# A change to a kernel

A Trainium2 kernel in raw Bass. Each change is traced through the code before it is run; then its result is given, and at the end why.

## The inputs

From the reference program:

~~~python
kernel_name = 'mk_decoder_postln_d1_seqx_r8_1d619e'
~~~

The reference program's inputs, by name, type and shape:

~~~text
x: float32 [4, 256, 128]
ctx_1024: float32 [4, 256, 128]
L0_attn_w_qkv: float32 [128, 384]
L0_attn_b_qkv: float32 [384]
L0_attn_w_out: float32 [128, 128]
L0_attn_b_out: float32 [128]
L0_xattn_Wq: float32 [128, 128]
L0_xattn_bq: float32 [128]
L0_xattn_Wk: float32 [128, 128]
L0_xattn_bk: float32 [128]
L0_xattn_Wv: float32 [128, 128]
L0_xattn_bv: float32 [128]
L0_xattn_Wo: float32 [128, 128]
L0_xattn_bo: float32 [128]
L0_ffn_router_w: float32 [16, 128]
L0_ffn_gate_up_w: float32 [16, 128, 256]
L0_ffn_down_w: float32 [16, 128, 128]
L0_ffn_shared_gate_w: float32 [256, 128]
L0_ffn_shared_up_w: float32 [256, 128]
L0_ffn_shared_down_w: float32 [128, 256]
~~~

## The kernel

This version passes the check below. Parts that the changes do not touch are left out, as marked.

~~~python
from contextlib import ExitStack
import numpy as np
import concourse.bass as bass
from concourse import mybir
F32 = mybir.dt.float32
F32R = mybir.dt.float32r
BF16 = mybir.dt.bfloat16
U32 = mybir.dt.uint32
ALU = mybir.AluOpType
ACT = mybir.ActivationFunctionType
AX = mybir.AxisListType
B, S, D, H, HD = 4, 256, 128, 16, 8
WINDOW = 128
HALF = WINDOW // 2
N_TOK = B * S
P = 128
NT = S // P
E, TOP_K, F = 16, 2, 128
NSH = 2
NE = E + NSH
EPS = 1e-5
SCALE = float(HD) ** -0.5
BAND = P + HALF
MASKED = -1e30
NJ = 2 * B
NPART = 3
KS_ROWS, KT_ROWS = 72, 75
AHEAD = 22
VW = 32
CH = S
CT = CH // P
NC = N_TOK // CH
PT_RING, W_RING = 8, 9
NS = 4
SPLIT0, SPLIT_STEP = 68, 4
POOL_OF_4 = 2
BAND_LAG = 1
W_AHEAD = 8
DOWN_LAG = 4
FULL_RING = 6
GU_CH = 2 * 2 * F
MOE0 = NJ * H
EARLY0, EARLY_STEP, EARLY = 105, 1, 23
LAST = MOE0 + NC * NE - EARLY + 12
BQ, BK, BV, XQ, XQS, XK, XKS, XV = range(8)
WQ, WQS, WK, WKS, WV, WO = range(6)
def is_local(j):
    return j < B
LOCAL_AT = {"q": -54, "q_hi": -51, "q_mid": -47, "k_stack": -42, "q_stack": -42, "v": -28, "neg_max": -6, "nm_turn": -4, "o_even": 14,
            "o_odd": 18, "norm0": 20, "norm1": 22, "o_turn": 24, "proj": 26, "ln": 27, "y_turn": 29}
CROSS_AT = {"k": -60, "k_hi": -57, "k_mid": -54, "k_stack": -46, "q": -34, "q_hi": -33, "q_mid": -32, "q_stack": -32, "v": -29,
            "neg_max": -7, "nm_turn": -6, "o_even": 13, "o_odd": 18, "norm0": 20, "norm1": 22, "o_turn": 24,
            "proj": 26, "ln": 28, "y_turn": 30, "route": 31, "gates": 33, "w_turn": 35}
LAST_AT = {"o_odd": 16, "norm0": 17, "norm1": 20, "o_turn": 21, "proj": 22, "ln": 25, "y_turn": 26, "route": 28,
           "gates": 36, "w_turn": 41}
MOVED = {("act", "cross", "o_even"): 1, ("act", "cross", "route"): 1, ("act", "last", "o_odd"): 1,
         ("act", "last", "q_hi"): -1, ("dve", "last", "gates"): -1, ("dve", "last", "ln"): -1,
         ("dve", "last", "norm1"): -1}
PV_LAG = 6
WARM = 16
def tasks_at(n, engine="pe"):
    out = []
    for j in range(NJ):
        at = {**(LOCAL_AT if is_local(j) else CROSS_AT), **(LAST_AT if j == NJ - 1 else {})}
        kind = "last" if j == NJ - 1 else "local" if is_local(j) else "cross"
        out += [(name, j) for name, d in at.items() if n == H * j + d + MOVED.get((engine, kind, name), 0)]
    return out
STEPS = range(-60, LAST)
A_TASKS = [t for n in STEPS for t in tasks_at(n) if t[0] in ("q", "k", "v", "nm_turn")]
K_ORDER = [j for n in STEPS for name, j in tasks_at(n) if name == ("q" if is_local(j) else "k")]
E_TASKS = [t for n in STEPS for t in tasks_at(n) if t[0] in ("norm0", "norm1", "o_turn", "proj", "y_turn", "route",
                                                             "w_turn")]
def unit_step(m):
    return EARLY0 + EARLY_STEP * m if m < EARLY else MOE0 + m - EARLY
def unit_at(n):
    found = [m for m in range(EARLY) if unit_step(m) == n] if n < MOE0 else [n - MOE0 + EARLY]
    return found[0] if found else None
def weigh_step(g):
    return 4 * g + PV_LAG if g < 4 * NJ - 1 else MOE0
def pool_bands(pair):
    return pair % 4 < POOL_OF_4
def bands_by_pool(pairs):
    return sum(pool_bands(pair) for pair in range(pairs))
TANH_LAST = 127
def expert_order(i):
    return (E + i) if i < NSH else i - NSH
def decoder_layer(nc, t, scratch_parts, scratch_w, out):
    ctx = ExitStack()
    with ctx:
        def sb(name, shape, dt=F32):
            return ctx.enter_context(nc.sbuf_tensor(name, shape, dt))
        def sem(name):
            return ctx.enter_context(nc.semaphore(name))
        def bank(name):
            return ctx.enter_context(nc.psum_tensor(name, [P, 512], F32))
        xT, ctxT = sb("xT", [P, N_TOK]), sb("ctxT", [P, N_TOK])
# ... lines 97 to 99 left out
        bias = sb("bias", [P, 8])
# ... lines 101 to 112 left out
        full = [sb("q_full", [P, S]), sb("k_full", [P, S])]
        rope = [sb("q_rope", [P, 2, S]), sb("k_rope", [P, 2, S])]
        rest = [sb("q_rest", [P, S]), sb("k_rest", [P, S])]
        parts = [sb("q_parts", [P, NPART, S], BF16), sb("k_parts", [P, NPART, S], BF16)]
        q_stack = [sb(f"q_stack{i}", [P, H, S], BF16) for i in range(NS)]
        k_stack = [sb(f"k_stack{i}", [P, H, S], BF16) for i in range(NS)]
        v_ones = [sb(f"v_ones{i}", [P, NT, H, VW]) for i in range(3)]
        row_max = [sb(f"row_max{i}", [P, NT, H]) for i in range(2)]
        nm_rest = sb("nm_rest", [P, 2, NT, H])
        nm = sb("nm", [P, NT, NPART, H], BF16)
        nm_t = sb("nm_t", [NPART * H, S], BF16)
        ones_t = sb("ones_t", [NPART, S], BF16)
        probs = sb("probs", [P, PT_RING, NT * S])
        oT = sb("oT", [P, 4, S])
        denom = sb("denom", [P, H])
# ... lines 128 to 159 left out
        ps_t = [bank("ps_t0"), bank("ps_t1")]
        ps_o = [bank("ps_o0"), bank("ps_o1")]
        ps_a, ps_e = bank("ps_a"), bank("ps_e")
        ld_first, ld_v, ld_cross, ld_tok = sem("ld_first"), sem("ld_v"), sem("ld_cross"), sem("ld_tok")
        masks_ready = sem("masks_ready")
        ld_gu, ld_route, ld_down = [sem("ld_gu0"), sem("ld_gu1")], sem("ld_route"), sem("ld_down")
        ones_made, ones_stacked, cols_fixed = sem("ones_made"), sem("ones_stacked"), sem("cols_fixed")
        res_ready = sem("res_ready")
        a_filled, e_filled = sem("a_filled"), sem("e_filled")
        roped = [sem("q_roped"), sem("k_roped")]
        full_ready = [sem("q_full_ready"), sem("k_full_ready")]
        hi_ready = [sem("q_hi"), sem("k_hi")]
        rest_ready = [sem("q_rest_ready"), sem("k_rest_ready")]
        mid_ready = [sem("q_mid_ready"), sem("k_mid_ready")]
        lo_ready = [sem("q_lo"), sem("k_lo")]
        scr_written = [sem("q_scr"), sem("k_scr")]
        stacked = [[sem(f"{x}_stacked{i}") for i in range(NS)] for x in "qk"]
        v_ready = sem("v_ready")
        s_scored, max_ready = sem("s_scored"), sem("max_ready")
        nm_ready, nm_turned = sem("nm_ready"), sem("nm_turned")
        nm_stacked = [sem(f"nm_stacked{i}") for i in range(2)]
        t_scored, exp_done = sem("t_scored"), sem("exp_done")
        banded = sem("banded")
        pv_done, o_out = sem("pv_done"), sem("o_out")
# ... lines 184 to 198 left out
        pool_step = sem("pool_step")
        def tok(b):
            return slice(b * S, (b + 1) * S)
        def a_turn(name, j):
            return A_TASKS.index((name, j))
        def e_turn(name, j):
            return E_TASKS.index((name, j))
        def turn_of(side, j):
            return K_ORDER.index(j) if side else j
        def sides_with_q(j):
            return (0, 1) if is_local(j) and j else (0,)
        def q_cols(j, kt):
            return (HALF * kt, BAND) if is_local(j) else (0, S)
        def routed(m):
            return (m // NE) * E + max(0, m % NE - NSH)
        def gu_bank(m):
            return ps_s[m % 2] if m < EARLY else (ps_t + ps_s)[(m - EARLY) % 4]
        def bank_before(m):
            before = [k for k in range(m) if gu_bank(k) is gu_bank(m)]
            return before[-1] if before else None
        def gate_up_of(m):
            return gu_bank(m)[:, 0:CH], gu_bank(m)[:, CH:2 * CH]
        def down_out(c):
            return (ps_a, ps_o[0], ps_o[1], ps_a)[c][:, 0:CT * D]
        def scratch_rows(j, side):
            flat = scratch_parts[j, side].rearrange("a p t -> (a p t)")
            return flat.rearrange("(r n) -> r n", n=H * S)
        block = ctx.enter_context(nc.Block())
        @block.sync
        def _(sp):
            sp.dma_start(w_attn[:, 0:2], t["w_attn"][:, 0:2]).then_inc(ld_first, 16)
            sp.dma_start(xT[:, tok(0)], t["xT"][:, tok(0)]).then_inc(ld_first, 16)
            sp.dma_start(bias[:], t["bias"]).then_inc(ld_first, 16)
            sp.dma_start(w_attn[:, 2:4], t["w_attn"][:, 2:4]).then_inc(ld_v, 16)
            sp.dma_start(xT[:, S:N_TOK], t["xT"][:, S:N_TOK]).then_inc(ld_tok, 16)
            sp.dma_start(x_tok[:], t["x"].rearrange("(n p) d -> p n d", p=P)).then_inc(ld_tok, 16)
            sp.dma_start(out_bias[:], t["out_bias"].partition_broadcast(P)).then_inc(ld_tok, 16)
            def write_parts(side, j):
                sp.wait_ge(lo_ready[side], turn_of(side, j) + 1)
                sp.wait_ge(mid_ready[side], turn_of(side, j) + 1)
                rows = scratch_rows(j, side)
                if side == 0:
                    dst = rows.rearrange("(a d) (h t) -> a (d h) t", a=NPART, h=H)
                    sp.dma_start(dst.rearrange("a p t -> p a t"), parts[side][:, :, :]).then_inc(scr_written[side], 16)
                else:
                    for b in range(NPART):
                        dst = rows.rearrange("(d b) (h t) -> b d h t", b=NPART, h=H)[b]
                        sp.dma_start(dst, parts[side][:, b, :]).then_inc(scr_written[side], 16)
            def read_stack(side, j):
                if j >= NS:
                    sp.wait_ge(t_scored, H * (j - NS + 1))
                rows = NPART * HD
                dst = (q_stack, k_stack)[side][j % NS][0:NPART * rows].rearrange("p h t -> p (h t)")
                src = scratch_rows(j, side)
                if side == 0:
                    sp.wait_ge(scr_written[0], 16 * (turn_of(0, j) + 1))
                    sp.dma_start(dst, src.unsqueeze(1).to_broadcast([rows, NPART, H * S])
                                 ).then_inc(stacked[0][j % NS], 16)
                else:
                    sp.wait_ge(scr_written[1], 16 * NPART * (turn_of(1, j) + 1))
                    for a in range(NPART):
                        sp.dma_start(dst[rows * a:rows * (a + 1)], src).then_inc(stacked[1][j % NS], 16)
            for n in STEPS:
                for name, j in tasks_at(n, "sp"):
                    if name == "q_mid":
                        if is_local(j):
                            write_parts(1, j)
                        write_parts(0, j)
                    if name == "k_mid":
                        write_parts(1, j)
                    if name == "k_stack":
                        read_stack(1, j)
                    if name == "q_stack":
                        read_stack(0, j)
                    if name == "q_stack" and j == 0:
                        sp.wait_ge(ones_made, 1)
                        for i in range(NS):
                            sp.dma_start(k_stack[i][KS_ROWS:KT_ROWS],
                                         ones_t[:, :].unsqueeze(1).to_broadcast([NPART, H, S])
                                         ).then_inc(ones_stacked, 16)
                    if name == "q_stack" and j == 1:
                        sp.dma_start(w_cross[:], t["w_cross"]).then_inc(ld_cross, 16)
                        sp.dma_start(ctxT[:], t["ctxT"]).then_inc(ld_cross, 16)
# ... lines 282 to 294 left out
                if unit is not None:
                    for m in (range(W_AHEAD) if unit == 0 else [unit + W_AHEAD - 1]):
# ... lines 297 to 301 left out
                        if r == 0:
                            sp.wait_ge(t_scored, H * (NJ - 3))
                        if r >= W_RING:
                            prev = r - W_RING
# ... lines 306 to 316 left out
        def _(pe):
            def first_scores(j, i):
                unit = H * j + i
                qt, pair = i // 8, i % 8
                k0, width = q_cols(j, qt)
                dst = ps_s[unit % 2]
                if i == 0:
                    pe.wait_ge(stacked[0][j % NS], 16 * (j // NS + 1))
                    pe.wait_ge(stacked[1][j % NS], 16 * NPART * (j // NS + 1))
                if unit >= 2:
                    pe.wait_ge(max_ready, unit - 1)
                if is_local(j):
                    if unit == 0:
                        pe.wait_ge(masks_ready, 3)
                    pe.matmul(dst[:, 0:2 * width],
                              ident_b[:, :],
                              band[:, qt * BAND:(qt + 1) * BAND].unsqueeze(1).to_broadcast([P, 2, BAND]),
                              start=True, stop=False, skip_group_check=True)
                for k in range(2):
                    h = 2 * pair + k
                    last = pe.matmul(dst[:, k * width:(k + 1) * width],
                                     q_stack[j % NS][0:KS_ROWS, h, qt * P:(qt + 1) * P],
                                     k_stack[j % NS][0:KS_ROWS, h, k0:k0 + width],
                                     start=not is_local(j), stop=True, skip_group_check=True)
                last.then_inc(s_scored, 1)
            def second_scores(j, h):
                unit = H * j + h
                dst = ps_t[unit % 2]
                if h == 0:
                    pe.wait_ge(nm_stacked[j % 2], 16 * (j // 2 + 1))
                    if j == 0:
                        pe.wait_ge(ones_stacked, 16 * NS)
                if unit >= 2:
                    pe.wait_ge(exp_done, unit - 1)
                width = q_cols(j, 0)[1]
                on_band = is_local(j) and not pool_bands(unit // 2)
                if on_band:
                    pe.matmul(dst[:, 0:NT * width], ident_b[:, :], band[:, :], start=True, stop=False,
                              skip_group_check=True)
                for kt in range(NT):
                    q0 = q_cols(j, kt)[0]
                    last = pe.matmul(dst[:, kt * width:(kt + 1) * width],
                                     k_stack[j % NS][0:KT_ROWS, h, kt * P:(kt + 1) * P],
                                     q_stack[j % NS][0:KT_ROWS, h, q0:q0 + width],
                                     start=not on_band, stop=True, skip_group_check=True)
                last.then_inc(t_scored, 1)
            def weigh_values(j, g):
                pe.wait_ge(exp_done, H * j + 4 * g + 4)
# ... lines 365 to 380 left out
            def turn_a(name, j):
                k = a_turn(name, j)
                if k:
                    last, i = A_TASKS[k - 1]
                    if last == "q" and is_local(i):
                        pe.wait_ge(full_ready[0], i + 1)
                        pe.wait_ge(full_ready[1], turn_of(1, i) + 1)
                    elif last == "q":
                        pe.wait_ge(roped[0], i - B + 1)
# ... lines 390 to 413 left out
            def task(name, j):
                b = j % B
                if name in ("q", "k"):
                    turn_a(name, j)
                    if is_local(j):
                        if j == 0:
                            pe.wait_ge(ld_first, 48)
                        if j == 1:
                            pe.wait_ge(ld_tok, 48)
                        pairs = [(w_attn[:, 0, :], xT), (w_attn[:, 1, :], xT)]
                    elif name == "q":
                        pe.wait_ge(yT_ready, b + 1)
                        pairs = [(w_cross[:, WQ, :], y1T), (w_cross[:, WQS, :], y1T)]
                    else:
                        pe.wait_ge(ld_cross, 64)
                        pairs = [(w_cross[:, WK, :], ctxT), (w_cross[:, WKS, :], ctxT)]
                    for k, (w, src) in enumerate(pairs):
                        dst = ps_o[0][:, 0:S] if k and j == 0 else ps_a[:, k * S:(k + 1) * S]
                        last = pe.matmul(dst, w, src[:, tok(b)], start=True, stop=True)
                    last.then_inc(a_filled, 1)
                elif name == "v":
                    turn_a(name, j)
                    if j == 0:
                        pe.wait_ge(ld_v, 16)
                    src, w = (xT, w_attn[:, 2, :]) if is_local(j) else (ctxT, w_cross[:, WV, :])
                    for kt in range(NT):
                        at = b * S + kt * P
                        last = pe.matmul(ps_a[:, kt * D:(kt + 1) * D], src[:, at:at + P], w, start=True, stop=True)
                    last.then_inc(a_filled, 1)
                elif name == "nm_turn":
                    turn_a(name, j)
                    pe.wait_ge(nm_ready, j + 1)
                    for qt in range(NT):
                        last = pe.transpose(ps_a[0:NPART * H, :].bitcast(BF16)[:, qt * P:(qt + 1) * P],
                                            nm[:, qt].rearrange("p a h -> p (a h)"), ident_b[:, :])
                    last.then_inc(a_filled, 1)
                elif name in ("norm0", "norm1"):
                    turn_e(name, j)
# ... lines 452 to 524 left out
            def turn_down(c):
                pe.wait_ge(down_out_T, c + 1)
                for k in range(CT):
                    last = pe.transpose(down_out(c)[:, k * P:(k + 1) * P], downT[:, k * P:(k + 1) * P], ident[:, :])
                last.then_inc(down_turned, 1)
            def keep_warm(products):
                pe.wait_ge(masks_ready, 3)
                for _ in range(products):
                    pe.matmul(ps_t[0][:, 0:NT * BAND], ident_b[:, :], band[:, :], start=True, stop=True,
                              skip_group_check=True)
# ... lines 535 to 557 left out
        def _(dve):
            chain = [0]
            def link(ins):
                chain[0] += 1
                ins.then_inc(dve_step, 1)
                dve.wait_ge(dve_step, chain[0])
            dve.memset(ones_t[:], 1.0).then_inc(ones_made, 1)
            dve.wait_ge(a_filled, 1)
            dve.tensor_scalar(full[1][:, :], ps_o[0][:, 0:S], bias[:, BK:BK + 1], None,
                              ALU.add).then_inc(full_ready[1], 1)
            dve.wait_ge(full_ready[1], 1)
            dve.tensor_copy(parts[1][:, 0, :], full[1][:, :]).then_inc(hi_ready[1], 1)
            dve.wait_ge(hi_ready[1], 1)
            dve.tensor_tensor(rest[1][:, :], full[1][:, :], parts[1][:, 0, :], ALU.subtract).then_inc(rest_ready[1], 1)
            dve.wait_ge(rest_ready[1], 1)
            dve.tensor_copy(parts[1][:, 1, :], rest[1][:, :]).then_inc(mid_ready[1], 1)
            dve.wait_ge(mid_ready[1], 1)
            dve.tensor_tensor(parts[1][:, 2, :], rest[1][:, :], parts[1][:, 1, :],
                              ALU.subtract).then_inc(lo_ready[1], 1)
            def maxima(j, i):
                unit = H * j + i
                qt, pair = i // 8, i % 8
                width = q_cols(j, 0)[1]
                dve.wait_ge(s_scored, unit + 1)
                if i == 0 and j >= 2:
                    dve.wait_ge(nm_ready, j - 1)
                dve.tensor_reduce(row_max[j % 2][:, qt, 2 * pair:2 * pair + 2],
                                  ps_s[unit % 2][:, 0:2 * width].rearrange("p (k w) -> p k w", k=2),
                                  AX.X, ALU.max).then_inc(max_ready, 1)
            def rope_side(side, j):
                b0 = (XQ, XK)[side]
                if side == 1:
                    dve.wait_ge(a_filled, a_turn("k", j) + 1)
                else:
                    dve.wait_ge(a_filled, a_turn("q", j) + 1)
                if j > B:
                    dve.wait_ge(full_ready[side], turn_of(side, j - 1) + 1)
                if j == B:
                    dve.wait_ge(ld_cross, 64)
                dve.scalar_tensor_tensor(rope[side][:, 0, :], ps_a[:, 0:S], bias[:, b0:b0 + 1], cos_t[:, :],
                                         ALU.add, ALU.mult)
                dve.scalar_tensor_tensor(rope[side][:, 1, :], ps_a[:, S:2 * S], bias[:, b0 + 1:b0 + 2], sin_t[:, :],
                                         ALU.add, ALU.mult).then_inc(roped[side], 1)
            def layer_norm_stats(src, st, mv, ve, tiles, ready):
                for k in range(tiles):
                    last = dve.bn_stats(st[:, k, :], src[:, k, :])
                link(last)
                for k in range(tiles):
                    last = dve.bn_aggr(mv[:, k, :], st[:, k, :])
                link(last)
                dve.tensor_scalar(ve[:, :], mv[:, :, 1], EPS, None, ALU.add).then_inc(ready, 1)
            def task(name, j):
                b = j % B
# ... lines 611 to 614 left out
                if name == "neg_max":
                    dve.wait_ge(max_ready, H * (j + 1))
                    if j >= 1:
                        dve.wait_ge(a_filled, a_turn("nm_turn", j - 1) + 1)
                    m = row_max[j % 2]
                    link(dve.tensor_scalar(nm[:, :, 0, :], m[:, :, :], -1.0, None, ALU.mult))
# ... lines 621 to 623 left out
                    dve.tensor_tensor(nm[:, :, 2, :], nm_rest[:, 0], nm[:, :, 1, :],
                                      ALU.subtract).then_inc(nm_ready, 1)
                if name in ("norm0", "norm1"):
                    qt = int(name[-1])
# ... lines 628 to 654 left out
                if name == "y_turn" and not is_local(j):
                    dve.wait_ge(yT_ready, j + 1)
                    dve.tensor_tensor(y2T_lo[:, tok(b)], ps_e[:, 0:S], y2T_hi[:, tok(b)].bitcast(F32),
                                      ALU.subtract).then_inc(y2_split, 1)
                if name == "route":
                    dve.wait_ge(e_filled, e_turn(name, j) + 1)
# ... lines 661 to 671 left out
                if name == "gates":
# ... lines 673 to 684 left out
                    link(last)
                    dve.tensor_tensor(w_full[:, :, :], w_full[:, :, :], pick[:, :, :], ALU.add).then_inc(w_ready, 1)
            def hidden(m):
                e = expert_order(m % NE)
# ... lines 689 to 702 left out
            def last_norm_stats(c):
                dve.wait_ge(down_turned, c + 1)
                if c:
                    dve.wait_ge(y3_ready, c)
                link(dve.tensor_tensor(z3[:, :, :].rearrange("p n d -> p (n d)"), down_out(c),
                                       y2[:, CT * c:CT * (c + 1), :].rearrange("p n d -> p (n d)"), ALU.add))
                layer_norm_stats(z3, stats3, mean_var3, var_eps3, CT, var3_ready)
            def last_norm(c):
                dve.wait_ge(rstd3_ready, c + 1)
                if c:
                    dve.wait_ge(stored, 16 * c)
                for k in range(CT):
                    last = dve.tensor_scalar(y3[:, k, :], z3[:, k, :], mean_var3[:, k, 0:1], rstd3[:, k:k + 1],
                                             ALU.subtract, ALU.mult)
                last.then_inc(y3_ready, 1)
# ... lines 718 to 729 left out
                        last_norm(c)
        @block.scalar
        def _(act):
            def exponentials(j, h):
                unit = H * j + h
                width = NT * q_cols(j, 0)[1]
                act.wait_ge(t_scored, unit + 1)
                if unit >= PT_RING:
                    act.wait_ge(pv_done, (unit - PT_RING) // 4 + 1)
                act.activation(probs[:, unit % PT_RING, 0:width], ps_t[unit % 2][:, 0:width], ACT.Exp,
                               scale=SCALE).then_inc(exp_done, 1)
            def hi_part(side, j):
                k = turn_of(side, j)
                act.wait_ge(full_ready[side], k + 1)
                if k:
                    act.wait_ge(scr_written[side], (16, 16 * NPART)[side] * k)
                act.activation(parts[side][:, 0, :], full[side][:, :], ACT.Copy).then_inc(hi_ready[side], 1)
            def mid_part(side, j):
                act.wait_ge(rest_ready[side], turn_of(side, j) + 1)
                act.activation(parts[side][:, 1, :], rest[side][:, :], ACT.Copy).then_inc(mid_ready[side], 1)
            def task(name, j):
                b = j % B
                if name == "q" and is_local(j):
                    act.wait_ge(a_filled, a_turn(name, j) + 1)
                    for side in ((0, 1) if j else (0,)):
                        if j:
                            act.wait_ge(rest_ready[side], turn_of(side, j))
                        ins = act.activation(full[side][:, :], ps_a[:, side * S:(side + 1) * S], ACT.Identity,
                                             bias=bias[:, BQ + side:BQ + side + 1])
                        ins.then_inc(full_ready[side], 1)
                if name == "q_hi":
                    for side in sides_with_q(j):
                        hi_part(side, j)
                if name == "k_hi":
                    hi_part(1, j)
                if name == "q_mid":
                    for side in sides_with_q(j):
                        mid_part(side, j)
                if name == "k_mid":
                    mid_part(1, j)
                if name == "v":
                    act.wait_ge(a_filled, a_turn(name, j) + 1)
                    if j < 3:
                        act.wait_ge(cols_fixed, j + 1)
                    else:
                        act.wait_ge(pv_done, 4 * (j - 2))
                    act.activation(v_ones[j % 3][:, :, :, 0:HD],
                                   ps_a[:, 0:NT * D].rearrange("p (n h c) -> p n h c", n=NT, c=HD),
                                   ACT.Copy).then_inc(v_ready, 1)
                if name == "nm_turn":
                    act.wait_ge(a_filled, a_turn(name, j) + 1)
                    if j:
                        act.wait_ge(nm_stacked[(j - 1) % 2], 16 * ((j - 1) // 2 + 1))
                    act.activation(nm_t[:, :], ps_a[0:NPART * H, :].bitcast(BF16)[:, 0:S],
                                   ACT.Copy).then_inc(nm_turned, 1)
                    act.wait_ge(nm_turned, j + 1)
                    if j >= NS:
                        act.wait_ge(t_scored, H * (j - NS + 1))
                    act.dma_start(q_stack[j % NS][KS_ROWS:KT_ROWS, :, :], nm_t[:, :]).then_inc(nm_stacked[j % 2], 16)
                if name in ("o_even", "o_odd"):
                    k = int(name == "o_odd")
# ... lines 791 to 793 left out
                    act.activation(oT[:, 2 * k:2 * k + 2, :].rearrange("p g s -> p (g s)"), ps_o[k][:, :],
                                   ACT.Copy).then_inc(o_out, 1)
                if name == "o_turn":
                    act.wait_ge(e_filled, e_turn(name, j) + 1)
                    col = BV if is_local(j) else XV
                    act.activation(oT_n[:, :], ps_e[:, 0:S], ACT.Identity,
                                   bias=bias[:, col:col + 1]).then_inc(o_turned, 1)
                if name == "y_turn":
                    act.wait_ge(e_filled, e_turn(name, j) + 1)
                    if is_local(j):
                        act.activation(y1T[:, tok(b)], ps_e[:, 0:S], ACT.Copy).then_inc(yT_ready, 1)
                    else:
                        act.activation(y2T[:, tok(b)], ps_e[:, 0:S], ACT.Copy)
                        act.activation(y2T_hi[:, tok(b)], ps_e[:, 0:S], ACT.Copy).then_inc(yT_ready, 1)
                if name == "route":
                    act.wait_ge(top_ready, b + 1)
                    act.activation(gate_e[:, :, :], top[:, :, 0:TOP_K], ACT.Exp, scale=-1.0).then_inc(gate_exp, 1)
                if name == "w_turn":
                    act.wait_ge(e_filled, e_turn(name, j) + 1)
                    if b:
                        act.wait_ge(w_scr, 16 * b)
                    act.activation(wT[:, :], ps_e[0:E, 0:S], ACT.Copy).then_inc(wT_ready, 1)
                    act.wait_ge(wT_ready, b + 1)
                    act.dma_start(scratch_w[:, tok(b)], wT[:]).then_inc(w_scr, 16)
            def gate(m):
                act.wait_ge(gu_done, m + 1)
                if m == 0:
                    act.wait_ge(t_scored, H * (NJ - 3))
                if m >= 2:
                    act.wait_ge(gu_read, m - 1)
                if unit_step(m) > TANH_LAST:
                    act.activation(silu[:, m % 2, :], gate_up_of(m)[0], ACT.Silu).then_inc(silu_done, 1)
                else:
                    act.activation(silu[:, m % 2, :], gate_up_of(m)[0], ACT.Tanh, scale=0.5).then_inc(silu_done, 1)
            for n in STEPS:
# ... lines 829 to 835 left out
                for c in range(NC):
                    if m == NE * (c + 1) + DOWN_LAG:
                        act.wait_ge(down_done, NE * (c + 1))
                        if c:
                            act.wait_ge(down_turned, c)
                        act.activation(downT, down_out(c), ACT.Copy).then_inc(down_out_T, 1)
        @block.gpsimd
        def _(pool):
# ... lines 844 to 862 left out
            def fix_columns(i):
                pool.memset(v_ones[i][:, :, :, HD + 1:VW], 0.0)
                pool.memset(v_ones[i][:, :, :, HD:HD + 1], 1.0).then_inc(cols_fixed, 1)
            def split(side, j):
                k = turn_of(side, j)
                pool.wait_ge(hi_ready[side], k + 1)
                if k:
                    pool.wait_ge(lo_ready[side], k)
                    pool.wait_ge(mid_ready[side], k)
                pool.tensor_tensor(rest[side][:, :], full[side][:, :], parts[side][:, 0, :],
                                   ALU.subtract).then_inc(rest_ready[side], 1)
            def lo_part(side, j):
                pool.wait_ge(mid_ready[side], turn_of(side, j) + 1)
                pool.wait_ge(rest_ready[side], turn_of(side, j) + 1)
                pool.tensor_tensor(parts[side][:, 2, :], rest[side][:, :], parts[side][:, 1, :],
                                   ALU.subtract).then_inc(lo_ready[side], 1)
            def sum_rope(side, j):
                pool.wait_ge(roped[side], j - B + 1)
                pool.wait_ge(rest_ready[side], turn_of(side, j))
                pool.tensor_tensor(full[side][:, :], rope[side][:, 0, :], rope[side][:, 1, :],
                                   ALU.add).then_inc(full_ready[side], 1)
            def task(name, j):
                b = j % B
                if name == "q" and not is_local(j):
                    sum_rope(0, j)
                if name == "k":
                    sum_rope(1, j)
                if name == "q_hi":
                    for side in sides_with_q(j):
                        split(side, j)
                if name == "k_hi":
                    split(1, j)
                if name == "q_mid":
                    for side in sides_with_q(j):
                        lo_part(side, j)
                if name == "k_mid":
                    lo_part(1, j)
                if name == "proj":
                    pool.wait_ge(var_ready, j + 1)
                    if j:
                        pool.wait_ge(y_ready, j)
                    pool.tensor_tensor(rstd[:, :], var_eps[:, :], half_neg[:, :], ALU.pow).then_inc(rstd_ready, 1)
                if name == "y_turn" and is_local(j):
                    pool.wait_ge(y_ready, j + 1)
                    pool.tensor_tensor(y1_res[:, b * NT:(b + 1) * NT, :], y1[:, b * NT:(b + 1) * NT, :],
                                       out_bias[:, 1, :].unsqueeze(1).to_broadcast([P, NT, D]),
                                       ALU.add).then_inc(y1_res_ready, 1)
            def split_weights(k):
                cols = slice(k * GU_CH, (k + 1) * GU_CH)
                pool.wait_ge(ld_gu[k % 2], 16 * (k // 2 + 1))
                pool.tensor_scalar(w_gu_hi[:, cols], w_gu[:, k % 2, :], 1.0, 0.0, ALU.mult,
                                   ALU.add).then_inc(gu_split, 1)
                pool.wait_ge(gu_split, 2 * k + 1)
                pool.tensor_tensor(w_gu_lo[:, cols], w_gu[:, k % 2, :], w_gu_hi[:, cols].bitcast(F32),
                                   ALU.subtract).then_inc(gu_split, 1)
            def keep_band(pair):
                if not pool_bands(pair):
                    return
                pool.wait_ge(exp_done, 2 * pair + 2)
                at = 2 * pair % PT_RING
                for first, width, base, sign in ((0, HALF, HALF, 1), (HALF, P, 0, -1), (BAND, P, 0, 1),
                                                 (BAND + P, HALF, 0, -1)):
                    cols = probs[:, at:at + 2, first:first + width]
                    last = pool.affine_select(out=cols, in_=cols, compare_op=ALU.is_ge, fill=0.0, base=base,
                                              pattern=[[0, 2], [sign, width]], channel_multiplier=-sign)
                last.then_inc(banded, 1)
            def gated(m):
                if expert_order(m % NE) < E:
                    r = routed(m)
                    pool.wait_ge(gu_read, m + 1)
                    pool.wait_ge(w_bc_ready[r % W_RING], 16 * (r // W_RING + 1))
                    if m >= FULL_RING:
                        pool.wait_ge(down_done, m - FULL_RING + 1)
                    pool.tensor_tensor(h_full[:, m % FULL_RING, :], h_raw[:, m % 2, :], w_bc[r % W_RING],
                                       ALU.mult).then_inc(h_ready, 1)
            for n in STEPS:
                if n in (-30, -18, -12):
                    fix_columns((-30, -18, -12).index(n))
                if n == -8:
                    pool.wait_ge(ld_tok, 48)
                    pool.tensor_tensor(x_tok[:, :, :], x_tok[:, :, :],
                                       out_bias[:, 0, :].unsqueeze(1).to_broadcast([P, B * NT, D]),
                                       ALU.add).then_inc(res_ready, 1)
                    pool.wait_ge(pool_step, 6)
                if n % 2 == BAND_LAG % 2 and 0 <= n - BAND_LAG < B * H:
# ... lines 948 to 965 left out
    def by_dim(w):
        return w.reshape(w.shape[:-1] + (H, HD)).swapaxes(-1, -2).reshape(w.shape)
    def swap_halves(w):
        s = w.shape
        return by_dim(w.reshape(s[:-1] + (H, 2, HD // 2))[..., ::-1, :].reshape(s))
# ... lines 971 to 991 left out
def _tables():
    inv_freq = (1.0 / 10000.0 ** (np.arange(0, HD, 2, dtype=np.float32) / np.float32(HD))).astype(np.float32)
    angle = np.arange(S, dtype=np.float32)[None, :] * inv_freq[:, None]
    cos, sin = np.cos(angle).astype(np.float32), np.sin(angle).astype(np.float32)
    return {
        "cos": np.repeat(np.concatenate([cos, cos]), H, axis=0),
        "sin": np.repeat(np.concatenate([-sin, sin]), H, axis=0),
        "iota": np.tile(np.arange(E, dtype=np.float32), (P, 1)),
    }
def kernel(**inputs):
# ... lines 1002 to 1006 left out
    t = {n: nc.dram_tensor(n + "_dram", a.shape, _mybir.dt.from_np(a.dtype), kind="ExternalInput").ap()
         for n, a in arrays.items()}
    scratch_parts = nc.dram_tensor("scratch_parts", [NJ, 2, NPART, P, S], _mybir.dt.bfloat16).ap()
    scratch_w = nc.dram_tensor("scratch_w", [E, N_TOK], _mybir.dt.float32).ap()
    out = nc.dram_tensor("out_dram", [N_TOK, D], _mybir.dt.float32, kind="ExternalOutput").ap()
# ... lines 1012 to 1015 left out
~~~

## The check

Each version is built for the chip and then run in the instruction-level simulator with its race detector on. The run must end, and the outputs must be finite and agree with the reference within bounds. A version can fail by a data race, a semaphore race, a deadlock, NaN or inf, wrong values, a read of memory that it has not written, or a refusal by the build. The simulator fills memory that was never written with NaN and refuses most reads of bytes that still belong to an earlier tile. The race detector takes semaphore waits and drains, with what follows from them, as order. Queue order serves between TensorE's matmuls and transposes, except in the row-tile case below; on another engine it does not order a compute instruction's write after an earlier compute instruction's read, whatever the distance. It also counts as data races, when nothing orders them, two engines on one PSUM bank and 32-partition quadrant, reads included; two matmuls from different row tiles of one tiling mode into one bank and quadrant; and two Pool instructions in which different Q7 cores both read or both write the same 16 partitions, the cores being counted from each operand's start partition. A wait on an engine's compute instruction covers its earlier compute instructions. Most reads of SBUF or PSUM bytes last written under another tensor's name are refused, padding included.

## Change 1, to the kernel above

~~~diff
--- before.py
+++ after.py
@@ -27,6 +27,8 @@
 KS_ROWS, KT_ROWS = 72, 75
 AHEAD = 22
 VW = 32
+TWO_ONES = 1.0 + 16256.0 / 8388608.0
+ONES0, ONES_ROWS = 64, 32
 CH = S
 CT = CH // P
 NC = N_TOK // CH
@@ -46,7 +48,7 @@
 WQ, WQS, WK, WKS, WV, WO = range(6)
 def is_local(j):
     return j < B
-LOCAL_AT = {"q": -54, "q_hi": -51, "q_mid": -47, "k_stack": -42, "q_stack": -42, "v": -28, "neg_max": -6, "nm_turn": -4, "o_even": 14,
+LOCAL_AT = {"q": -56, "q_hi": -53, "q_mid": -47, "k_stack": -42, "q_stack": -42, "v": -28, "neg_max": -6, "nm_turn": -4, "o_even": 14,
             "o_odd": 18, "norm0": 20, "norm1": 22, "o_turn": 24, "proj": 26, "ln": 27, "y_turn": 29}
 CROSS_AT = {"k": -60, "k_hi": -57, "k_mid": -54, "k_stack": -46, "q": -34, "q_hi": -33, "q_mid": -32, "q_stack": -32, "v": -29,
             "neg_max": -7, "nm_turn": -6, "o_even": 13, "o_odd": 18, "norm0": 20, "norm1": 22, "o_turn": 24,
@@ -121,7 +123,6 @@
         nm_rest = sb("nm_rest", [P, 2, NT, H])
         nm = sb("nm", [P, NT, NPART, H], BF16)
         nm_t = sb("nm_t", [NPART * H, S], BF16)
-        ones_t = sb("ones_t", [NPART, S], BF16)
         probs = sb("probs", [P, PT_RING, NT * S])
         oT = sb("oT", [P, 4, S])
         denom = sb("denom", [P, H])
@@ -161,9 +162,10 @@
         ps_o = [bank("ps_o0"), bank("ps_o1")]
         ps_a, ps_e = bank("ps_a"), bank("ps_e")
         ld_first, ld_v, ld_cross, ld_tok = sem("ld_first"), sem("ld_v"), sem("ld_cross"), sem("ld_tok")
+        ld_x = sem("ld_x")
         masks_ready = sem("masks_ready")
         ld_gu, ld_route, ld_down = [sem("ld_gu0"), sem("ld_gu1")], sem("ld_route"), sem("ld_down")
-        ones_made, ones_stacked, cols_fixed = sem("ones_made"), sem("ones_stacked"), sem("cols_fixed")
+        ones_made, cols_fixed = sem("ones_made"), sem("cols_fixed")
         res_ready = sem("res_ready")
         a_filled, e_filled = sem("a_filled"), sem("e_filled")
         roped = [sem("q_roped"), sem("k_roped")]
@@ -174,6 +176,7 @@
         lo_ready = [sem("q_lo"), sem("k_lo")]
         scr_written = [sem("q_scr"), sem("k_scr")]
         stacked = [[sem(f"{x}_stacked{i}") for i in range(NS)] for x in "qk"]
+        half_stacked = [sem("q_half_stacked"), sem("k_half_stacked")]
         v_ready = sem("v_ready")
         s_scored, max_ready = sem("s_scored"), sem("max_ready")
         nm_ready, nm_turned = sem("nm_ready"), sem("nm_turned")
@@ -206,7 +209,13 @@
         def turn_of(side, j):
             return K_ORDER.index(j) if side else j
         def sides_with_q(j):
-            return (0, 1) if is_local(j) and j else (0,)
+            return (0, 1) if is_local(j) and j > 1 else (0,)
+        def parts_of(side, j):
+            if j == 1:
+                return probs[:, side, 0:NPART * S // 2].bitcast(BF16).rearrange("p (a s) -> p a s", a=NPART)
+            return parts[side]
+        def score_of(j, i):
+            return (i % 8 // 4, 4 * (i // 8) + i % 4) if j == 0 else (i // 8, i % 8)
         def q_cols(j, kt):
             return (HALF * kt, BAND) if is_local(j) else (0, S)
         def routed(m):
@@ -223,59 +232,62 @@
         def scratch_rows(j, side):
             flat = scratch_parts[j, side].rearrange("a p t -> (a p t)")
             return flat.rearrange("(r n) -> r n", n=H * S)
+        def halves(j):
+            return (slice(0, H // 2), slice(H // 2, H)) if j == 0 else (slice(0, H),)
+        def write_q(eng, j):
+            eng.wait_ge(lo_ready[0], j + 1)
+            eng.wait_ge(mid_ready[0], j + 1)
+            dst = scratch_rows(j, 0).rearrange("(a d) (h t) -> a (d h) t", a=NPART, h=H)
+            eng.dma_start(dst.rearrange("a p t -> p a t"), parts_of(0, j)[:, :, :]).then_inc(scr_written[0], 16)
+        def write_k(eng, j):
+            rows = scratch_rows(j, 1).rearrange("(d b) (h t) -> b d h t", b=NPART, h=H)
+            for b, ready in enumerate((hi_ready, mid_ready, lo_ready)):
+                eng.wait_ge(ready[1], turn_of(1, j) + 1)
+                eng.dma_start(rows[b], parts_of(1, j)[:, b, :]).then_inc(scr_written[1], 16)
+        def stack_rows(side, j, heads):
+            dst = (q_stack, k_stack)[side][j % NS][0:KS_ROWS, heads, :].rearrange("p h t -> p (h t)")
+            src = scratch_rows(j, side).rearrange("r (h t) -> r h t", h=H)[:, heads, :].rearrange("r h t -> r (h t)")
+            return dst, src
+        def stack_sem(side, j, heads):
+            return half_stacked[side] if heads.stop < H else stacked[side][j % NS]
+        def read_q(eng, j, heads):
+            if j >= NS:
+                eng.wait_ge(t_scored, H * (j - NS + 1))
+            eng.wait_ge(scr_written[0], 16 * (j + 1))
+            dst, src = stack_rows(0, j, heads)
+            eng.dma_start(dst, src.unsqueeze(1).to_broadcast([NPART * HD, NPART, src.shape[1]])
+                          ).then_inc(stack_sem(0, j, heads), 16)
+        def read_k(eng, j, heads):
+            if j >= NS:
+                eng.wait_ge(t_scored, H * (j - NS + 1))
+            else:
+                eng.wait_ge(ones_made, j + 1)
+            eng.wait_ge(scr_written[1], 16 * NPART * (turn_of(1, j) + 1))
+            dst, src = stack_rows(1, j, heads)
+            rows = NPART * HD
+            for a in range(NPART):
+                eng.dma_start(dst[rows * a:rows * (a + 1)], src).then_inc(stack_sem(1, j, heads), 16)
         block = ctx.enter_context(nc.Block())
         @block.sync
         def _(sp):
             sp.dma_start(w_attn[:, 0:2], t["w_attn"][:, 0:2]).then_inc(ld_first, 16)
-            sp.dma_start(xT[:, tok(0)], t["xT"][:, tok(0)]).then_inc(ld_first, 16)
-            sp.dma_start(bias[:], t["bias"]).then_inc(ld_first, 16)
             sp.dma_start(w_attn[:, 2:4], t["w_attn"][:, 2:4]).then_inc(ld_v, 16)
-            sp.dma_start(xT[:, S:N_TOK], t["xT"][:, S:N_TOK]).then_inc(ld_tok, 16)
+            sp.dma_start(xT[:, S:N_TOK], t["xT"][:, S:N_TOK]).then_inc(ld_x, 16)
             sp.dma_start(x_tok[:], t["x"].rearrange("(n p) d -> p n d", p=P)).then_inc(ld_tok, 16)
             sp.dma_start(out_bias[:], t["out_bias"].partition_broadcast(P)).then_inc(ld_tok, 16)
-            def write_parts(side, j):
-                sp.wait_ge(lo_ready[side], turn_of(side, j) + 1)
-                sp.wait_ge(mid_ready[side], turn_of(side, j) + 1)
-                rows = scratch_rows(j, side)
-                if side == 0:
-                    dst = rows.rearrange("(a d) (h t) -> a (d h) t", a=NPART, h=H)
-                    sp.dma_start(dst.rearrange("a p t -> p a t"), parts[side][:, :, :]).then_inc(scr_written[side], 16)
-                else:
-                    for b in range(NPART):
-                        dst = rows.rearrange("(d b) (h t) -> b d h t", b=NPART, h=H)[b]
-                        sp.dma_start(dst, parts[side][:, b, :]).then_inc(scr_written[side], 16)
-            def read_stack(side, j):
-                if j >= NS:
-                    sp.wait_ge(t_scored, H * (j - NS + 1))
-                rows = NPART * HD
-                dst = (q_stack, k_stack)[side][j % NS][0:NPART * rows].rearrange("p h t -> p (h t)")
-                src = scratch_rows(j, side)
-                if side == 0:
-                    sp.wait_ge(scr_written[0], 16 * (turn_of(0, j) + 1))
-                    sp.dma_start(dst, src.unsqueeze(1).to_broadcast([rows, NPART, H * S])
-                                 ).then_inc(stacked[0][j % NS], 16)
-                else:
-                    sp.wait_ge(scr_written[1], 16 * NPART * (turn_of(1, j) + 1))
-                    for a in range(NPART):
-                        sp.dma_start(dst[rows * a:rows * (a + 1)], src).then_inc(stacked[1][j % NS], 16)
             for n in STEPS:
                 for name, j in tasks_at(n, "sp"):
-                    if name == "q_mid":
-                        if is_local(j):
-                            write_parts(1, j)
-                        write_parts(0, j)
+                    if name == "q_mid" and is_local(j):
+                        write_k(sp, j)
+                    if name == "q_mid" and j > 1:
+                        write_q(sp, j)
                     if name == "k_mid":
-                        write_parts(1, j)
+                        write_k(sp, j)
                     if name == "k_stack":
-                        read_stack(1, j)
-                    if name == "q_stack":
-                        read_stack(0, j)
-                    if name == "q_stack" and j == 0:
-                        sp.wait_ge(ones_made, 1)
-                        for i in range(NS):
-                            sp.dma_start(k_stack[i][KS_ROWS:KT_ROWS],
-                                         ones_t[:, :].unsqueeze(1).to_broadcast([NPART, H, S])
-                                         ).then_inc(ones_stacked, 16)
+                        for half in halves(j):
+                            read_k(sp, j, half)
+                    if name == "q_stack" and j:
+                        read_q(sp, j, slice(0, H))
                     if name == "q_stack" and j == 1:
                         sp.dma_start(w_cross[:], t["w_cross"]).then_inc(ld_cross, 16)
                         sp.dma_start(ctxT[:], t["ctxT"]).then_inc(ld_cross, 16)
@@ -317,10 +329,13 @@
         def _(pe):
             def first_scores(j, i):
                 unit = H * j + i
-                qt, pair = i // 8, i % 8
+                qt, pair = score_of(j, i)
                 k0, width = q_cols(j, qt)
                 dst = ps_s[unit % 2]
-                if i == 0:
+                if i == 0 and j == 0:
+                    pe.wait_ge(half_stacked[0], 16)
+                    pe.wait_ge(half_stacked[1], 16 * NPART)
+                if i == (0 if j else 8):
                     pe.wait_ge(stacked[0][j % NS], 16 * (j // NS + 1))
                     pe.wait_ge(stacked[1][j % NS], 16 * NPART * (j // NS + 1))
                 if unit >= 2:
@@ -344,8 +359,6 @@
                 dst = ps_t[unit % 2]
                 if h == 0:
                     pe.wait_ge(nm_stacked[j % 2], 16 * (j // 2 + 1))
-                    if j == 0:
-                        pe.wait_ge(ones_stacked, 16 * NS)
                 if unit >= 2:
                     pe.wait_ge(exp_done, unit - 1)
                 width = q_cols(j, 0)[1]
@@ -419,7 +432,7 @@
                         if j == 0:
                             pe.wait_ge(ld_first, 48)
                         if j == 1:
-                            pe.wait_ge(ld_tok, 48)
+                            pe.wait_ge(ld_x, 16)
                         pairs = [(w_attn[:, 0, :], xT), (w_attn[:, 1, :], xT)]
                     elif name == "q":
                         pe.wait_ge(yT_ready, b + 1)
@@ -428,7 +441,7 @@
                         pe.wait_ge(ld_cross, 64)
                         pairs = [(w_cross[:, WK, :], ctxT), (w_cross[:, WKS, :], ctxT)]
                     for k, (w, src) in enumerate(pairs):
-                        dst = ps_o[0][:, 0:S] if k and j == 0 else ps_a[:, k * S:(k + 1) * S]
+                        dst = ps_o[j][:, 0:S] if k and j < 2 else ps_a[:, k * S:(k + 1) * S]
                         last = pe.matmul(dst, w, src[:, tok(b)], start=True, stop=True)
                     last.then_inc(a_filled, 1)
                 elif name == "v":
@@ -561,22 +574,31 @@
                 chain[0] += 1
                 ins.then_inc(dve_step, 1)
                 dve.wait_ge(dve_step, chain[0])
-            dve.memset(ones_t[:], 1.0).then_inc(ones_made, 1)
-            dve.wait_ge(a_filled, 1)
-            dve.tensor_scalar(full[1][:, :], ps_o[0][:, 0:S], bias[:, BK:BK + 1], None,
-                              ALU.add).then_inc(full_ready[1], 1)
-            dve.wait_ge(full_ready[1], 1)
-            dve.tensor_copy(parts[1][:, 0, :], full[1][:, :]).then_inc(hi_ready[1], 1)
-            dve.wait_ge(hi_ready[1], 1)
-            dve.tensor_tensor(rest[1][:, :], full[1][:, :], parts[1][:, 0, :], ALU.subtract).then_inc(rest_ready[1], 1)
-            dve.wait_ge(rest_ready[1], 1)
-            dve.tensor_copy(parts[1][:, 1, :], rest[1][:, :]).then_inc(mid_ready[1], 1)
-            dve.wait_ge(mid_ready[1], 1)
-            dve.tensor_tensor(parts[1][:, 2, :], rest[1][:, :], parts[1][:, 1, :],
-                              ALU.subtract).then_inc(lo_ready[1], 1)
+            def rows_of_ones(i):
+                dve.memset(k_stack[i][ONES0:ONES0 + ONES_ROWS].rearrange("p h s -> p (h s)").bitcast(F32),
+                           TWO_ONES).then_inc(ones_made, 1)
+            rows_of_ones(0)
+            rows_of_ones(1)
+            for j in range(2):
+                part = parts_of(1, j)
+                dve.wait_ge(a_filled, j + 1)
+                dve.tensor_scalar(full[1][:, :], ps_o[j][:, 0:S], bias[:, BK:BK + 1], None,
+                                  ALU.add).then_inc(full_ready[1], 1)
+                dve.wait_ge(full_ready[1], j + 1)
+                dve.tensor_copy(part[:, 0, :], full[1][:, :]).then_inc(hi_ready[1], 1)
+                dve.wait_ge(hi_ready[1], j + 1)
+                dve.tensor_tensor(rest[1][:, :], full[1][:, :], part[:, 0, :],
+                                  ALU.subtract).then_inc(rest_ready[1], 1)
+                dve.wait_ge(rest_ready[1], j + 1)
+                dve.tensor_copy(part[:, 1, :], rest[1][:, :]).then_inc(mid_ready[1], 1)
+                dve.wait_ge(mid_ready[1], j + 1)
+                dve.tensor_tensor(part[:, 2, :], rest[1][:, :], part[:, 1, :],
+                                  ALU.subtract).then_inc(lo_ready[1], 1)
+            for i in range(2, NS):
+                rows_of_ones(i)
             def maxima(j, i):
                 unit = H * j + i
-                qt, pair = i // 8, i % 8
+                qt, pair = score_of(j, i)
                 width = q_cols(j, 0)[1]
                 dve.wait_ge(s_scored, unit + 1)
                 if i == 0 and j >= 2:
@@ -730,6 +752,8 @@
                         last_norm(c)
         @block.scalar
         def _(act):
+            act.dma_start(xT[:, tok(0)], t["xT"][:, tok(0)]).then_inc(ld_first, 16)
+            act.dma_start(bias[:], t["bias"]).then_inc(ld_first, 16)
             def exponentials(j, h):
                 unit = H * j + h
                 width = NT * q_cols(j, 0)[1]
@@ -741,17 +765,17 @@
             def hi_part(side, j):
                 k = turn_of(side, j)
                 act.wait_ge(full_ready[side], k + 1)
-                if k:
+                if k > 1:
                     act.wait_ge(scr_written[side], (16, 16 * NPART)[side] * k)
-                act.activation(parts[side][:, 0, :], full[side][:, :], ACT.Copy).then_inc(hi_ready[side], 1)
+                act.activation(parts_of(side, j)[:, 0, :], full[side][:, :], ACT.Copy).then_inc(hi_ready[side], 1)
             def mid_part(side, j):
                 act.wait_ge(rest_ready[side], turn_of(side, j) + 1)
-                act.activation(parts[side][:, 1, :], rest[side][:, :], ACT.Copy).then_inc(mid_ready[side], 1)
+                act.activation(parts_of(side, j)[:, 1, :], rest[side][:, :], ACT.Copy).then_inc(mid_ready[side], 1)
             def task(name, j):
                 b = j % B
                 if name == "q" and is_local(j):
                     act.wait_ge(a_filled, a_turn(name, j) + 1)
-                    for side in ((0, 1) if j else (0,)):
+                    for side in sides_with_q(j):
                         if j:
                             act.wait_ge(rest_ready[side], turn_of(side, j))
                         ins = act.activation(full[side][:, :], ps_a[:, side * S:(side + 1) * S], ACT.Identity,
@@ -765,6 +789,11 @@
                 if name == "q_mid":
                     for side in sides_with_q(j):
                         mid_part(side, j)
+                    if j < 2:
+                        write_q(act, j)
+                if name == "q_stack" and j == 0:
+                    for half in halves(j):
+                        read_q(act, j, half)
                 if name == "k_mid":
                     mid_part(1, j)
                 if name == "v":
@@ -869,12 +898,12 @@
                 if k:
                     pool.wait_ge(lo_ready[side], k)
                     pool.wait_ge(mid_ready[side], k)
-                pool.tensor_tensor(rest[side][:, :], full[side][:, :], parts[side][:, 0, :],
+                pool.tensor_tensor(rest[side][:, :], full[side][:, :], parts_of(side, j)[:, 0, :],
                                    ALU.subtract).then_inc(rest_ready[side], 1)
             def lo_part(side, j):
                 pool.wait_ge(mid_ready[side], turn_of(side, j) + 1)
                 pool.wait_ge(rest_ready[side], turn_of(side, j) + 1)
-                pool.tensor_tensor(parts[side][:, 2, :], rest[side][:, :], parts[side][:, 1, :],
+                pool.tensor_tensor(parts_of(side, j)[:, 2, :], rest[side][:, :], parts_of(side, j)[:, 1, :],
                                    ALU.subtract).then_inc(lo_ready[side], 1)
             def sum_rope(side, j):
                 pool.wait_ge(roped[side], j - B + 1)
@@ -939,7 +968,7 @@
                 if n in (-30, -18, -12):
                     fix_columns((-30, -18, -12).index(n))
                 if n == -8:
-                    pool.wait_ge(ld_tok, 48)
+                    pool.wait_ge(ld_tok, 32)
                     pool.tensor_tensor(x_tok[:, :, :], x_tok[:, :, :],
                                        out_bias[:, 0, :].unsqueeze(1).to_broadcast([P, B * NT, D]),
                                        ALU.add).then_inc(res_ready, 1)
~~~

### Trace

1. The hunks, in order.
- Constants: `TWO_ONES`, `ONES0`, `ONES_ROWS`. Local `q` moves -54 to -56, `q_hi` -51 to -53.
- `ones_t` and `ones_stacked` go; `ld_x` and `half_stacked` come.
- Helpers: `sides_with_q` is (0,) for j=0 and 1; `parts_of` puts j=1's parts in `probs[:, side, 0:384]`; `score_of` reorders j=0's units; `halves`, `write_q`, `write_k`, `read_q`, `read_k` replace SP's functions.
- SP: xT(0) and bias loads move to ACT; the rest of xT counts on `ld_x`.
- PE: half waits for j=0; j=1's K product goes to `ps_o[1]`.
- DVE: memsets rows 64..95 of each `k_stack`, and prepares K for j=0 and 1.
- ACT: `write_q` for j<2, `read_q` for j=0, `if k > 1` in `hi_part`.
- Pool: `parts_of`, and `ld_tok` 32.

2. Is the ones constant right? bf16 1.0 is 0x3F80, so two are 0x3F803F80. As fp32 that is 1 + 0x3F80/2^23, and 0x3F80 = 16256. `TWO_ONES` is exact. The view of `k_stack[i][64:96]` is 4096 bf16, so 2048 fp32 words, in SBUF, starting on partition 64. The bytes are under the name `k_stack`.

3. The memset covers rows 64..71, which the stack DMA also writes (`0:KS_ROWS`, 72 rows). Can the memset land last? `read_k` has `eng.wait_ge(ones_made, j + 1)` for j<4, and DVE increments in order of i, so slot j is made before its DMA. For j=4 slot 0 is reused after `t_scored` 16; rows 72..74 stay ones. With `ones_stacked` gone, what orders PE's read of rows 72..74? SP waits `ones_made`, then issues DMAs that raise `stacked[1]`, and PE waits on that. Closed for the four slots.

4. Loads. `ld_first` gets 16 from SP and 32 from ACT; PE waits 48, the whole sum. `bias` readers on DVE and ACT wait `a_filled`, which follows. `ld_x` has one DMA and PE waits 16 at j=1 before v(1) or later projections in `A_TASKS`. `ld_tok` keeps two DMAs, and Pool waits 32. Further waiters on `ld_tok` in the omitted lines cannot be seen.

5. Task order. Local q now falls at -56, -40, -24, -8; v at -28, -12, 4, 20; nm_turn(0) at -4; cross k(4) at 4. `A_TASKS` begins q0, q1, v0, q2, v1, q3, nm0, as with -54, -38, -22, -6. `K_ORDER` stays 0..7, and `STEPS` begins at -60, so no task is lost.

6. K by DVE for j=0 and 1. PE writes `ps_o[0]` and `ps_o[1]`; DVE waits `a_filled` 1 and 2, which are q0 and q1. `turn_a` after q1 waits `full_ready[0]` 2 and `full_ready[1]` 2, so v(0) and the later writes of `ps_o[1]` by weigh_values follow DVE's read. ACT reads `ps_a` meanwhile, another bank.

7. Does DVE's j=1 trip overwrite something still being read on its own queue? `full[1]` was read by j=0's copy and first subtract; `rest_ready[1]` 1 was waited on. `rest[1]` was also read by j=0's low subtract, whose `lo_ready` DVE never waits on. But before the j=1 subtract stands `dve.wait_ge(full_ready[1], j + 1)` with value 2, raised by an instruction after that low subtract. A wait on a compute instruction covers the engine's earlier compute ones. The suspicion fails. The new parts lie in `probs`, not `parts[1]`.

8. Hand-over at j=2. ACT writes `full[1]` after `rest_ready[1]` 2. `hi_part(1,2)` has k=2 and waits `scr_written[1]` 96, so both K writes are done. Pool's split waits `hi_ready` 3, `lo_ready` 2 and `mid_ready` 2. DVE's increments 1 and 2 therefore precede ACT's and Pool's third on each counter; no wait can be met by the wrong increment.

9. `hi_part(0,1)` drops the wait for `scr_written[0]` 16. Its target is `probs[:, 0]`, while the DMA of j=0 reads `parts[0]`; disjoint. `full[0]` for j=1 is written after `rest_ready[0]` 1, and Pool's split followed `hi_ready[0]` 1. Pool's split(0,1) waits `lo_ready[0]` 1 before it rewrites `rest[0]`. Closed.

10. Riskiest: the borrowed `probs` slots 0 and 1. 384 fp32 columns give 768 bf16 = 3 x 256, within 512 fp32. Can `exponentials(0, 0)` overwrite parts still being read? On ACT, `hi_part(0,2)` and `hi_part(1,2)` stand at step -21 and wait `scr_written[0]` 32 and `scr_written[1]` 96. Those totals need the j=1 DMAs complete, since write_q(2) and write_k(2) depend on these same `hi_part`s. The last of the DMAs on each side followed Pool's or DVE's `lo_ready` 2, hence their reads. Unit 0's exponential follows maxima and nm work for j=0, near step 0, later on the ACT queue. Ordered, under one tensor name.

11. DMA counters. `scr_written[0]`: ACT's write_q(0), then ACT's own read_q(0) wait of 16 at step -42, then write_q(1) at -31; SP waits 32 at -26 before issuing write_q(2) at -15. `scr_written[1]`: 48 waited at -42 before write_k(1) at -31. The Trainium skill warns that two in-flight DMAs can fill one count together; here every wait needs the full total of everything issued. In `write_k`, sending part 0 once `hi_ready` is met leaves DVE or ACT writing other columns; the next `hi_part` on `parts[1]` waits 48*k, and mid and low follow it.

12. Halves for j=0. `stack_rows` takes 8 heads, 2048 columns; source [24,3,2048] against 72 rows. Heads 0..7 raise `half_stacked[0]` to 16 and `half_stacked[1]` to 48; heads 8..15 raise `stacked[0][0]` and `stacked[1][0]` to 16 and 48. `score_of(0, i)`: i=0 is (0,0), i=4 is (1,0), i=7 is (1,3), i=8 is (0,4), i=15 is (1,7): each pair once, the second half exactly from i=8, where PE waits. `maxima` uses the same map, and neg_max takes all 16. For j=4, `stacked[0][0]` needs 32: 16 plus 16. Agrees.

13. Deadlock? DVE blocks until q1, step -40. PE's q1 needs `full_ready[0]` 1, `full_ready[1]` 1 and `ld_x`. ACT's write_q(0) needs `lo_ready[0]` 1 from Pool, which needs ACT's mid_part just before it. SP's read_k(0) needs `ones_made` 1, DVE's first instruction; slots 2 and 3 are made before DVE's main loop, SP needs them at -10 and 6. No cycle. The engine loops calling `task` are omitted; the printed `q_stack` branch fits ACT's dispatch only if it passes every task, which no line contradicts.

14. The count of semaphores rises by two, SBUF does not grow. No printed line yields a fault. The riskiest access is the exponentials' write over j=1's parts in `probs`, closed by `act.wait_ge(scr_written[side], ...)` in `hi_part` at j=2. The forecast is a pass, the residue lying in omitted waits.

Verdict before the run: it passes the check (chance of passing: 86 in 100).

### Result

The version passed the check. It also gave the right result on a Trainium2 chip.

## Why change 1 passed

A near version failed with a semaphore race:

~~~text
SemaphoreRace: PE (I-439) waits for semaphore $129 q_stacked0 >= 16, which can be met by Activation (I-3630) (incremented it to 16) and also by Activation (I-3632) (incremented it to 32): on hardware the wait may pass after either.
~~~

From that version to this one:

~~~diff
--- before.py
+++ after.py
@@ -177,4 +177,5 @@
         scr_written = [sem("q_scr"), sem("k_scr")]
         stacked = [[sem(f"{x}_stacked{i}") for i in range(NS)] for x in "qk"]
+        half_stacked = [sem("q_half_stacked"), sem("k_half_stacked")]
         v_ready = sem("v_ready")
         s_scored, max_ready = sem("s_scored"), sem("max_ready")
@@ -216,8 +217,4 @@
         def score_of(j, i):
             return (i % 8 // 4, 4 * (i // 8) + i % 4) if j == 0 else (i // 8, i % 8)
-        def reads(side, j):
-            return (1, NPART)[side] * (2 if j == 0 else 1)
-        def reads_until(side, j):
-            return sum(reads(side, i) for i in range(j % NS, j + 1, NS))
         def q_cols(j, kt):
             return (HALF * kt, BAND) if is_local(j) else (0, S)
@@ -252,4 +249,6 @@
             src = scratch_rows(j, side).rearrange("r (h t) -> r h t", h=H)[:, heads, :].rearrange("r h t -> r (h t)")
             return dst, src
+        def stack_sem(side, j, heads):
+            return half_stacked[side] if heads.stop < H else stacked[side][j % NS]
         def read_q(eng, j, heads):
             if j >= NS:
@@ -258,5 +257,5 @@
             dst, src = stack_rows(0, j, heads)
             eng.dma_start(dst, src.unsqueeze(1).to_broadcast([NPART * HD, NPART, src.shape[1]])
-                          ).then_inc(stacked[0][j % NS], 16)
+                          ).then_inc(stack_sem(0, j, heads), 16)
         def read_k(eng, j, heads):
             if j >= NS:
@@ -268,5 +267,5 @@
             rows = NPART * HD
             for a in range(NPART):
-                eng.dma_start(dst[rows * a:rows * (a + 1)], src).then_inc(stacked[1][j % NS], 16)
+                eng.dma_start(dst[rows * a:rows * (a + 1)], src).then_inc(stack_sem(1, j, heads), 16)
         block = ctx.enter_context(nc.Block())
         @block.sync
@@ -335,9 +334,9 @@
                 dst = ps_s[unit % 2]
                 if i == 0 and j == 0:
-                    pe.wait_ge(stacked[0][0], 16)
-                    pe.wait_ge(stacked[1][0], 16 * NPART)
-                elif i == 0 or (i == 8 and j == 0):
-                    pe.wait_ge(stacked[0][j % NS], 16 * reads_until(0, j))
-                    pe.wait_ge(stacked[1][j % NS], 16 * reads_until(1, j))
+                    pe.wait_ge(half_stacked[0], 16)
+                    pe.wait_ge(half_stacked[1], 16 * NPART)
+                if i == (0 if j else 8):
+                    pe.wait_ge(stacked[0][j % NS], 16 * (j // NS + 1))
+                    pe.wait_ge(stacked[1][j % NS], 16 * NPART * (j // NS + 1))
                 if unit >= 2:
                     pe.wait_ge(max_ready, unit - 1)
~~~

The place where this could most easily break is j=0, whose Q and K stacks now arrive as two halves. Heads 0 to 7 must be known complete while the DMA for heads 8 to 15 may already be in flight. `return half_stacked[side] if heads.stop < H else stacked[side][j % NS]` gives the first half its own counter. PE waits `half_stacked[0]` 16 and `half_stacked[1]` 48 before unit 0, and the `stacked` totals from `if i == (0 if j else 8):`. Each wait asks for all that has been issued on its counter.

The near version sent both halves to `stacked[0][j % NS]` and had PE wait `pe.wait_ge(stacked[0][0], 16)`. The message names that wait: `q_stacked0 >= 16`, which two Activation instructions can meet, one raising it to 16 and the other to 32. They are likely the two `read_q` DMAs of j=0, issued back to back with no wait for the first. The deciding rule is in the message and in the Trainium skill's DMA page: with two DMAs in flight on one semaphore, the later one's engine completions can fill the earlier one's count, so a transfer that a wait does not count needs another semaphore, unless it is ordered after that wait or after the transfers that the wait counts. The K side had the same shape, 48 out of 96; the message does not name it.

The trace in hindsight. The forecast was right. Step 12 decided it: the half and full counters, with `score_of` putting heads 0 to 7 in units 0 to 7. Step 11 cited the sharing rule, but applied it to `scr_written` only.

Step 2 says "so 2048 fp32 words": a row of `k_stack` holds 16 x 256 = 4096 bf16, which is 2048 fp32 words; that count holds, so the step stands. Recounted likewise, 16256, 768 columns, 48 and 96 hold.

Step 13 rested on the omitted dispatch loops, step 4 on unseen `ld_tok` waiters, step 10 on the unseen step of the exponentials. The pass settles these doubts for the simulator, and the chip run gave the right result.

To carry over. When one DMA is split in two so that a consumer can start on the first part, check that the wait for the first part uses a semaphore which the second does not increment, unless the second is ordered after that wait or after the first's completion.
